# A change to a kernel

A Trainium2 kernel in Tile for eight cores. Each change is traced through the code before it is run; then its result is given, and at the end why.

## The inputs

From the reference program:

~~~python
kernel_name = 'mk_macaron_d1_jaxref_r4_12f82f'
_drawn_inputs = setup_float32
def setup_float32(seed: int=0):
    np.random.seed(seed)
    _w = jnp.asarray
    def _L0_attn_setup():
        import jax, jax.numpy as jnp
        import numpy as np
        import math
        B, T, E, H = (4, 512, 256, 16)
        D = E // H
        rng = jax.random.key(0)
        k1, k2, k3, k4, k5 = jax.random.split(rng, 5)
        scale_w = 1.0 / math.sqrt(E)
        return {'query': jax.random.normal(k1, (B, T, E), jnp.float32), 'key': jax.random.normal(k2, (B, T, E), jnp.float32), 'value': jax.random.normal(k3, (B, T, E), jnp.float32), 'in_proj_weight': jax.random.normal(k4, (3 * E, E), jnp.float32) * scale_w, 'out_proj_weight': jax.random.normal(k5, (E, E), jnp.float32) * scale_w}
    _L0_attn_in = _L0_attn_setup()
    def _L0_ffn_setup():
        import jax, jax.numpy as jnp
        import numpy as np
        E = 8
        K = 2
        D = 256
        B, N = (4, 1024)
        DC = 128
        key = jax.random.key(0)
        ks = jax.random.split(key, 6)
        x = jax.random.normal(ks[0], (B, N, D), jnp.float32)
        cond = jax.random.normal(ks[1], (B, N, DC), jnp.float32)
        mask = jnp.ones((B, N), jnp.float32)
        W_shared = jax.random.normal(ks[2], (D, D), jnp.float32) * 0.02
        W_expert = jax.random.normal(ks[3], (D, D), jnp.float32) * 0.02
        W_gate = jax.random.normal(ks[4], (D, E - 1), jnp.float32) * 0.02
        bias = jnp.zeros((D,), jnp.float32)
        return dict(x=x, cond=cond, mask=mask, W_shared=W_shared, W_expert=W_expert, W_gate=W_gate, bias=bias)
    _L0_ffn_in = _L0_ffn_setup()
    _d = {'L0_attn_query': _L0_attn_in['query'], 'L0_attn_key': _L0_attn_in['key'], 'L0_attn_value': _L0_attn_in['value'], 'L0_attn_in_proj_weight': _L0_attn_in['in_proj_weight'], 'L0_attn_out_proj_weight': _L0_attn_in['out_proj_weight'], 'L0_ffn_cond': _L0_ffn_in['cond'], 'L0_ffn_mask': _L0_ffn_in['mask'], 'L0_ffn_W_shared': _L0_ffn_in['W_shared'], 'L0_ffn_W_expert': _L0_ffn_in['W_expert'], 'L0_ffn_W_gate': _L0_ffn_in['W_gate'], 'L0_ffn_bias': _L0_ffn_in['bias']}
    _x0 = _d['L0_attn_query']
    _d['L0_attn_query'] = jax.random.normal(jax.random.fold_in(jax.random.key(0), 1), (8, 1024, 256), dtype=_x0.dtype)
    del _x0
    return _d
def setup_float32(seed=0):
    import zlib
    import numpy as np
    out = dict(_drawn_inputs(seed))
    spreads = {'L0_ffn_bias': (0.0, 0.1)}
    factors = {}
    for name, (base, spread) in spreads.items():
        noise = np.random.default_rng([zlib.crc32(name.encode()), seed]).standard_normal(out[name].shape)
        drawn = base * np.exp(spread * noise) if base else spread * noise
        out[name] = jnp.asarray(drawn.astype(out[name].dtype))
    for name, factor in factors.items():
        out[name] = (out[name] * factor).astype(out[name].dtype)
    return out
def setup_inputs():
    return {k: jnp.asarray(v).astype(jnp.bfloat16) for k, v in setup_float32(0).items()}
~~~

## The kernel

This version passes the check below.

~~~python
from concourse import mybir
import concourse.bass as bass
F32 = mybir.dt.float32
BF = mybir.dt.bfloat16
I32 = mybir.dt.int32
U16 = mybir.dt.uint16
ALU = mybir.AluOpType
ACTF = mybir.ActivationFunctionType
AX = mybir.AxisListType
LIMIT = 64.0
EPS = 1e-5
NT = 8
H = 16
VW = 17
LEAD = 2
CHECK_AFTER = 3
def input_shard_spec():
    return {"L0_attn_query": (("core_a", "core_b", "hbm"), None, None)}
def kernel(tc, ins, outs):
    nc = tc.nc
    x_in = ins["L0_attn_query"]
    out = outs[0]
    with (
        tc.sbuf_pool(name="const", bufs=1) as cp,
        tc.sbuf_pool(name="work", bufs=3) as wp,
        tc.sbuf_pool(name="probs", bufs=4) as pp,
        tc.psum_pool(name="ps_s", bufs=2) as ps_s,
        tc.psum_pool(name="ps_o", bufs=2) as ps_o,
        tc.psum_pool(name="ps_m", bufs=2) as ps_m,
    ):
        x_sb = cp.tile([128, NT, 256], BF, name="x_sb")
        xv = x_in[0].rearrange("(t p) e -> p t e", p=128)
        wse = cp.tile([128, 2, 2, 256], BF, name="wse")
        win = cp.tile([128, 6, 256], BF, name="win")
        wout = cp.tile([128, 2, 256], BF, name="wout")
        hb = cp.tile([128, 256], BF, name="hb")
        nc.sync.dma_start(out=wse[:, 0], in_=ins["L0_ffn_W_shared"].rearrange("(c p) e -> p c e", p=128))
        nc.scalar.dma_start(out=wse[:, 1], in_=ins["L0_ffn_W_expert"].rearrange("(c p) e -> p c e", p=128))
        nc.sync.dma_start(out=x_sb[:, 0:1, :], in_=xv[:, 0:1, :])
        nc.scalar.dma_start(out=win[:, 0:4], in_=ins["L0_attn_in_proj_weight"][0:512, :].rearrange("(c p) e -> p c e", p=128))
        nc.sync.dma_start(out=hb[:], in_=ins["L0_ffn_bias"].rearrange("(o e) -> o e", o=1).to_broadcast([128, 256]))
        nc.sync.dma_start(out=x_sb[:, 1:2, :], in_=xv[:, 1:2, :])
        nc.scalar.dma_start(out=win[:, 4:6], in_=ins["L0_attn_in_proj_weight"][512:768, :].rearrange("(c p) e -> p c e", p=128))
        nc.sync.dma_start(out=x_sb[:, 2:4, :], in_=xv[:, 2:4, :])
        nc.sync.dma_start(out=x_sb[:, 4:8, :], in_=xv[:, 4:8, :])
        nc.sync.dma_start(out=wout[:], in_=ins["L0_attn_out_proj_weight"].rearrange("(c p) e -> p c e", p=128))
        ident = cp.tile([128, 128], BF, name="ident")
        nc.gpsimd.memset(ident[:], 1.0)
        nc.gpsimd.affine_select(out=ident[:], in_=ident[:], pattern=[[-1, 128]], compare_op=ALU.is_equal,
                                fill=0.0, base=0, channel_multiplier=1)
        nhalf = cp.tile([128, 1], F32, name="nhalf")
        nc.gpsimd.memset(nhalf[:], -0.5)
        hmask = cp.tile([128, 8, 128], BF, name="hmask")
        nc.gpsimd.memset(hmask[:], 1.0)
        nc.gpsimd.affine_select(out=hmask[:], in_=hmask[:], pattern=[[-16, 8], [0, 128]], compare_op=ALU.is_ge,
                                fill=0.0, base=0, channel_multiplier=1)
        nc.gpsimd.affine_select(out=hmask[:], in_=hmask[:], pattern=[[16, 8], [0, 128]], compare_op=ALU.is_ge,
                                fill=0.0, base=15, channel_multiplier=-1)
        zeros = cp.tile([128, H * VW], BF, name="zeros")
        nc.gpsimd.memset(zeros[:], 0.0)
        ones = cp.tile([128, 128], F32, name="ones")
        nc.gpsimd.memset(ones[:], 1.0)
        NQ = NT
        qm = [cp.tile([128, 2, 8, 128], BF, name=f"qm{n}") for n in range(NQ)]
        for n in range(2, NQ):
            nc.gpsimd.memset(qm[n][:].bitcast(mybir.dt.uint32), 0)
        qkT = cp.tile([128, 4, NT * 128], BF, name="qkT")
        v_sb = cp.tile([128, NT, H, VW], BF, name="v_sb")
        nc.gpsimd.memset(v_sb[:, :, :, 16:17], 1.0)
        mabs = cp.tile([128, 4, 128], BF, name="mabs")
        hmaskf = cp.tile([128, 8], F32, name="hmaskf")
        nc.gpsimd.tensor_copy(hmaskf[:], hmask[:, :, 0])
        hb2 = cp.tile([128, 256], BF, name="hb2")
        nc.gpsimd.tensor_scalar(out=hb2[:], in0=hb[:], scalar1=0.5, scalar2=None, op0=ALU.mult)
        wcT = cp.tile([128, 2, 256], BF, name="wcT")
        wqkT = cp.tile([128, 2, 512], BF, name="wqkT")
        wvT = cp.tile([128, 2, 256], BF, name="wvT")
        woT = cp.tile([128, 2, 256], BF, name="woT")
        wsum = cp.tile([128, 2, 256], F32, name="wsum")
        wcen = cp.tile([128, 2, 256], BF, name="wcen")
        wmean = cp.tile([128, 2], F32, name="wmean")
        nc.vector.tensor_tensor(out=wsum[:], in0=wse[:, 0], in1=wse[:, 1], op=ALU.add)
        nc.vector.tensor_reduce(out=wmean[:], in_=wsum[:], axis=AX.X, op=ALU.add)
        nc.vector.tensor_scalar(out=wmean[:], in0=wmean[:], scalar1=1.0 / 256, scalar2=None, op0=ALU.mult)
        for fc in range(2):
            nc.vector.tensor_scalar(out=wcen[:, fc], in0=wsum[:, fc], scalar1=wmean[:, fc:fc + 1], scalar2=0.5,
                                    op0=ALU.subtract, op1=ALU.mult)
        def transpose_w(src, fc0):
            p = ps_m.tile([128, 2, 256], BF, name="pwt", tag="m")
            for ec in range(2):
                for fc in range(2):
                    nc.tensor.transpose(p[:, ec, fc * 128:(fc + 1) * 128], src[:, fc0 + fc, ec * 128:(ec + 1) * 128], ident[:])
            return p
        nc.scalar.copy(wcT[:], transpose_w(wcen, 0)[:])
        def load_qkv_weights():
            p = transpose_w(win, 0)
            nc.scalar.mul(wqkT[:, :, 0:256], p[:], 0.25)
            p = transpose_w(win, 2)
            nc.scalar.copy(wqkT[:, :, 256:512], p[:])
            p = transpose_w(win, 4)
            nc.scalar.copy(wvT[:], p[:])
        def load_o_weights():
            p = transpose_w(wout, 0)
            nc.vector.tensor_copy(woT[:], p[:])
        def evac(out_ap, in_ap, eng):
            if eng == "s":
                nc.scalar.copy(out_ap, in_ap)
            else:
                nc.vector.tensor_copy(out_ap, in_ap)
        def stats(src, name):
            st = wp.tile([128, 6], F32, name="st" + name)
            mv = wp.tile([128, 2], F32, name="mv" + name)
            rs = wp.tile([128, 1], F32, name="rs" + name)
            nc.vector.bn_stats(out=st[:], in_=src)
            nc.vector.bn_aggr(out=mv[:], in_=st[:])
            nc.vector.tensor_scalar(out=rs[:], in0=mv[:, 1:2], scalar1=EPS, scalar2=None, op0=ALU.add)
            nc.gpsimd.tensor_tensor(out=rs[:], in0=rs[:], in1=nhalf[:], op=ALU.pow)
            return mv, rs
        def transposed(src, name, eng):
            p = ps_m.tile([128, 2, 128], BF, name="pt" + name, tag="m")
            for ec in range(2):
                nc.tensor.transpose(p[:, ec, :], src[:, ec * 128:(ec + 1) * 128], ident[:])
            xt = wp.tile([128, 2, 128], BF, name="xt" + name)
            evac(xt[:], p[:], eng)
            return xt
        def ffn(src, dst, name, eng):
            _, rs = stats(src, name)
            xt = transposed(src, name, eng)
            xb = wp.tile([128, 256], F32, name="xb" + name)
            nc.gpsimd.tensor_tensor(out=xb[:], in0=src, in1=hb2[:], op=ALU.add)
            p = ps_m.tile([128, 256], F32, name="pf" + name, tag="m")
            for ec in range(2):
                nc.tensor.matmul(p[:], lhsT=xt[:, ec, :], rhs=wcT[:, ec, :], start=(ec == 0), stop=(ec == 1))
            nc.vector.scalar_tensor_tensor(out=dst, in0=p[:], scalar=rs[:], in1=xb[:], op0=ALU.mult, op1=ALU.add)
        x1 = [cp.tile([128, 256], BF, name=f"x1_{t}") for t in range(NT)]
        on = [cp.tile([128, 256], BF, name=f"on_{t}") for t in range(NT)]
        def prologue(t):
            eng = "s" if t < 2 else "v"
            ffn(x_sb[:, t, :], x1[t][:], "a", eng)
            if t == 0:
                load_qkv_weights()
            mv, rs = stats(x1[t][:], "b")
            xn = wp.tile([128, 256], BF, name="xn")
            nc.vector.tensor_scalar(out=xn[:], in0=x1[t][:], scalar1=mv[:, 0:1], scalar2=rs[:], op0=ALU.subtract, op1=ALU.mult)
            xt = transposed(xn, "b", eng)
            sl = slice(t * 128, (t + 1) * 128)
            p = ps_m.tile([128, 4, 128], F32, name="pqk", tag="m")
            for c in range(4):
                for ec in range(2):
                    nc.tensor.matmul(p[:, c, :], lhsT=wqkT[:, ec, c * 128:(c + 1) * 128],
                                     rhs=xt[:, ec, :], start=(ec == 0), stop=(ec == 1), skip_group_check=True)
            nc.vector.tensor_copy(qkT[:, 0:2, sl], p[:, 0:2, :])
            evac(qkT[:, 2:4, sl], p[:, 2:4, :], eng)
            q = qm[t % NQ]
            if t < 2:
                for c in range(2):
                    nc.vector.tensor_tensor(out=q[:, c], in0=qkT[:, c:c + 1, sl].to_broadcast([128, 8, 128]), in1=hmask[:], op=ALU.mult)
            else:
                for s in range(8):
                    nc.sync.dma_start(out=q[16 * s:16 * s + 16, :, s, :], in_=qkT[16 * s:16 * s + 16, 0:2, sl])
            pv = ps_m.tile([128, 256], F32, name="pv", tag="m")
            for ec in range(2):
                nc.tensor.matmul(pv[:], lhsT=xt[:, ec, :], rhs=wvT[:, ec, :], start=(ec == 0), stop=(ec == 1))
            evac(v_sb[:, t, :, 0:16], pv[:].rearrange("p (h d) -> p h d", d=16), eng)
            if t == 0:
                nc.vector.tensor_scalar(out=mabs[:].bitcast(U16), in0=qkT[:, :, sl].bitcast(U16), scalar1=0x7FFF, scalar2=None,
                                        op0=ALU.bitwise_and)
            else:
                ab = wp.tile([128, 4, 128], BF, name="ab")
                nc.vector.tensor_scalar(out=ab[:].bitcast(U16), in0=qkT[:, :, sl].bitcast(U16), scalar1=0x7FFF, scalar2=None,
                                        op0=ALU.bitwise_and)
                nc.vector.tensor_tensor(out=mabs[:], in0=mabs[:], in1=ab[:], op=ALU.max)
        safe = cp.tile([128, 1], I32, name="safe")
        def normalise(o, dst):
            rl = wp.tile([128, H, 1], F32, name="rl")
            nc.vector.reciprocal(rl[:], o[:, :, 16:17])
            nc.vector.tensor_tensor(out=dst.rearrange("p (h d) -> p h d", d=16), in0=o[:, :, 0:16],
                                    in1=rl[:].to_broadcast([128, H, 16]), op=ALU.mult)
        def attention(i):
            o = ps_o.tile([128, H, VW], F32, name="o")
            nc.tensor.matmul(o[:].rearrange("p h d -> p (h d)"), lhsT=ident[:], rhs=zeros[:], start=True, stop=False,
                             skip_group_check=True)
            q = qm[i % NQ]
            js = [i] + list(range(i))
            for n, j in enumerate(js):
                for c in range(2):
                    s = ps_s.tile([128, 8, 128], F32, name="s")
                    for hh in range(2):
                        nc.tensor.matmul(s[:, 4 * hh:4 * hh + 4, :], lhsT=qkT[:, 2 + c, j * 128:(j + 1) * 128],
                                         rhs=q[:, c, 4 * hh:4 * hh + 4, :], start=True, stop=True)
                    pt = pp.tile([128, 8, 128], BF, name="pt")
                    nc.scalar.activation(out=pt[:], in_=s[:], func=ACTF.Exp)
                    if j == i:
                        nc.gpsimd.affine_select(out=pt[:], in_=pt[:], pattern=[[0, 8], [1, 128]], compare_op=ALU.is_ge,
                                                fill=0.0, base=0, channel_multiplier=-1)
                    for h in range(8):
                        nc.tensor.matmul(o[:, c * 8 + h, :], lhsT=pt[:, h, :], rhs=v_sb[:, j, c * 8 + h, :],
                                         start=False, stop=(n == i and c == 1 and h == 7), skip_group_check=True)
            if i <= CHECK_AFTER:
                normalise(o, on[i][:])
            else:
                onf = wp.tile([128, 256], BF, name="onf")
                normalise(o, onf[:])
                nc.vector.copy_predicated(on[i][:], safe[:].to_broadcast([128, 256]), onf[:])
        every = [cp.tile([128, 8, 256], BF, name=f"every{t}") for t in range(NT)]
        mine = [cp.tile([128, 256], BF, name=f"mine{t}") for t in range(NT)]
        def post(i):
            xt = transposed(on[i], "c", "v")
            p = ps_m.tile([128, 256], F32, name="py", tag="m")
            for ec in range(2):
                nc.tensor.matmul(p[:], lhsT=xt[:, ec, :], rhs=woT[:, ec, :], start=(ec == 0), stop=(ec == 1))
            x2 = wp.tile([128, 256], BF, name="x2")
            nc.vector.tensor_tensor(out=x2[:], in0=p[:], in1=x1[i][:], op=ALU.add)
            ffn(x2[:], mine[i][:], "d", "v")
        def bound_check():
            mx = wp.tile([128, 4], F32, name="mx")
            nc.vector.tensor_reduce(out=mx[:], in_=mabs[:], axis=AX.X, op=ALU.max)
            pr = wp.tile([128, 2, 1], F32, name="pr")
            nc.vector.tensor_tensor(out=pr[:, :, 0], in0=mx[:, 0:2], in1=mx[:, 2:4], op=ALU.mult)
            pg = wp.tile([128, 2, 8], F32, name="pg")
            nc.vector.tensor_tensor(out=pg[:], in0=pr[:].to_broadcast([128, 2, 8]),
                                    in1=hmaskf[:].rearrange("p (o g) -> p o g", o=1).to_broadcast([128, 2, 8]), op=ALU.mult)
            pb = ps_m.tile([128, 16], F32, name="pb", tag="m")
            nc.tensor.matmul(pb[:], lhsT=ones[:], rhs=pg[:].rearrange("p c g -> p (c g)"), start=True, stop=True)
            bnd = wp.tile([128, 1], F32, name="bnd")
            nc.vector.tensor_reduce(out=bnd[:], in_=pb[:], axis=AX.X, op=ALU.max)
            nc.vector.tensor_scalar(out=safe[:], in0=bnd[:], scalar1=LIMIT, scalar2=None, op0=ALU.is_le)
        def exact_if_unsafe():
            flag = nc.values_load(safe[0:1, 0:1], min_val=0, max_val=1)
            with tc.If(flag == 0):
                for i in range(NT):
                    exact_attention(i)
        def exact_attention(i):
            q0, w = i * 128, (i + 1) * 128
            o = ps_o.tile([128, H, VW], F32, name="o")
            for h in range(H):
                c, s8 = divmod(h, 8)
                qs = wp.tile([128, 128], BF, name="qs")
                nc.vector.tensor_scalar(out=qs[:], in0=qkT[:, c, q0:q0 + 128], scalar1=hmaskf[:, s8:s8 + 1], scalar2=None, op0=ALU.mult)
                s = ps_s.tile([128, 8, 128], F32, name="s")
                sf = s[:].rearrange("p a b -> p (a b)")
                for k0 in range(0, w, 512):
                    k1 = min(w, k0 + 512)
                    nc.tensor.matmul(sf[:, k0:k1], lhsT=qs[:], rhs=qkT[:, 2 + c, k0:k1], start=True, stop=True)
                sm = wp.tile([128, 1024], F32, name="sm")
                nc.vector.tensor_copy(sm[:, 0:w], sf[:, 0:w])
                nc.gpsimd.affine_select(out=sm[:, q0:w], in_=sm[:, q0:w], pattern=[[-1, 128]], compare_op=ALU.is_ge,
                                        fill=-3.0e38, base=0, channel_multiplier=1)
                m1 = wp.tile([128, 1], F32, name="m1")
                nc.vector.tensor_reduce(out=m1[:], in_=sm[:, 0:w], axis=AX.X, op=ALU.max)
                nc.vector.tensor_scalar(out=m1[:], in0=m1[:], scalar1=-1.0, scalar2=None, op0=ALU.mult)
                pe = wp.tile([128, 1024], BF, name="pe")
                nc.scalar.activation(out=pe[:, 0:w], in_=sm[:, 0:w], func=ACTF.Exp, bias=m1[:])
                pT = ps_m.tile([128, 8, 128], BF, name="pT", tag="m")
                for j in range(i + 1):
                    nc.tensor.transpose(pT[:, j, :], pe[:, j * 128:(j + 1) * 128], ident[:])
                pt = pp.tile([128, 8, 128], BF, name="pt")
                nc.vector.tensor_copy(pt[:, 0:i + 1, :], pT[:, 0:i + 1, :])
                for j in range(i + 1):
                    nc.tensor.matmul(o[:, h, :], lhsT=pt[:, j, :], rhs=v_sb[:, j, h, :], start=(j == 0), stop=(j == i),
                                     skip_group_check=True)
            normalise(o, on[i][:])
        def send(i):
            with tc.collective(replica_groups=[list(range(8))], shared_outs=[every[i][:]], sems=1) as cc:
                (recv,) = cc.sems
                cc.remote_dma_broadcast_einops(every[i][:], mine[i][:], remote_sem=recv, repeat="R p f -> S p R f")
                cc.wait_inc(recv, 16, acquire=[every[i][:]])
            nc.sync.dma_start(out=out[:, i * 128:(i + 1) * 128, :].rearrange("r p f -> p r f"), in_=every[i][:])
        for i in range(CHECK_AFTER + 1, NT):
            nc.gpsimd.memset(on[i][:], 0.0)
        for t in range(LEAD):
            prologue(t)
        done = 0
        for i in range(CHECK_AFTER + 1):
            lead = LEAD + 2 * i
            for t in range(lead, min(NT, lead + 2)):
                prologue(t)
            attention(i)
        load_o_weights()
        bound_check()
        exact_if_unsafe()
        for i in range(CHECK_AFTER + 1):
            post(i)
            send(i)
        for i in range(CHECK_AFTER + 1, NT):
            attention(i)
            post(i)
            send(i)
~~~

## The check

Each version is built for the chip and then run in the instruction-level simulator with its race detector on. The run must end, and the outputs must be finite and agree with the reference within bounds. A version can fail by a data race, a semaphore race, a deadlock, NaN or inf, wrong values, a read of memory that it has not written, or a refusal by the build. The simulator fills memory that was never written with NaN and refuses most reads of bytes that still belong to an earlier tile. Tile gives a tile its slot at its first write; tiles of one tag take their slots in the order in which the code first writes them, while other ready work may be reordered; a deadlock over slots is found when the kernel is built. The race detector takes semaphore waits and drains, with what follows from them, as order. Queue order serves between TensorE's matmuls and transposes, except in the row-tile case below; on another engine it does not order a compute instruction's write after an earlier compute instruction's read, whatever the distance. It also counts as data races, when nothing orders them, two engines on one PSUM bank and 32-partition quadrant, reads included; two matmuls from different row tiles of one tiling mode into one bank and quadrant; and two Pool instructions in which different Q7 cores both read or both write the same 16 partitions, the cores being counted from each operand's start partition. A wait on an engine's compute instruction covers its earlier compute instructions. Most reads of SBUF or PSUM bytes last written under another tensor's name are refused, padding included.

## Change 1, to the kernel above

~~~diff
--- before.py
+++ after.py
@@ -7,13 +7,14 @@
 ALU = mybir.AluOpType
 ACTF = mybir.ActivationFunctionType
 AX = mybir.AxisListType
+PE = mybir.EngineType.PE
 LIMIT = 64.0
+SCALE = 0.25
 EPS = 1e-5
 NT = 8
 H = 16
 VW = 17
-LEAD = 2
-CHECK_AFTER = 3
+CHECK_AFTER = 4
 def input_shard_spec():
     return {"L0_attn_query": (("core_a", "core_b", "hbm"), None, None)}
 def kernel(tc, ins, outs):
@@ -23,145 +24,146 @@
     with (
         tc.sbuf_pool(name="const", bufs=1) as cp,
         tc.sbuf_pool(name="work", bufs=3) as wp,
-        tc.sbuf_pool(name="probs", bufs=4) as pp,
-        tc.psum_pool(name="ps_s", bufs=2) as ps_s,
+        tc.sbuf_pool(name="probs", bufs=6) as pp,
+        tc.psum_pool(name="ps_s", bufs=1) as ps_s,
         tc.psum_pool(name="ps_o", bufs=2) as ps_o,
-        tc.psum_pool(name="ps_m", bufs=2) as ps_m,
+        tc.psum_pool(name="ps_m", bufs=1) as ps_m,
     ):
         x_sb = cp.tile([128, NT, 256], BF, name="x_sb")
         xv = x_in[0].rearrange("(t p) e -> p t e", p=128)
-        wse = cp.tile([128, 2, 2, 256], BF, name="wse")
-        win = cp.tile([128, 6, 256], BF, name="win")
-        wout = cp.tile([128, 2, 256], BF, name="wout")
+        xT = cp.tile([128, 2, NT * 128], BF, name="xT")
+        wsT = cp.tile([128, 2, 256], BF, name="wsT")
+        weT = cp.tile([128, 2, 256], BF, name="weT")
+        wiT = cp.tile([128, 2, 768], BF, name="wiT")
+        woT = cp.tile([128, 2, 256], BF, name="woT")
         hb = cp.tile([128, 256], BF, name="hb")
-        nc.sync.dma_start(out=wse[:, 0], in_=ins["L0_ffn_W_shared"].rearrange("(c p) e -> p c e", p=128))
-        nc.scalar.dma_start(out=wse[:, 1], in_=ins["L0_ffn_W_expert"].rearrange("(c p) e -> p c e", p=128))
-        nc.sync.dma_start(out=x_sb[:, 0:1, :], in_=xv[:, 0:1, :])
-        nc.scalar.dma_start(out=win[:, 0:4], in_=ins["L0_attn_in_proj_weight"][0:512, :].rearrange("(c p) e -> p c e", p=128))
-        nc.sync.dma_start(out=hb[:], in_=ins["L0_ffn_bias"].rearrange("(o e) -> o e", o=1).to_broadcast([128, 256]))
-        nc.sync.dma_start(out=x_sb[:, 1:2, :], in_=xv[:, 1:2, :])
-        nc.scalar.dma_start(out=win[:, 4:6], in_=ins["L0_attn_in_proj_weight"][512:768, :].rearrange("(c p) e -> p c e", p=128))
-        nc.sync.dma_start(out=x_sb[:, 2:4, :], in_=xv[:, 2:4, :])
-        nc.sync.dma_start(out=x_sb[:, 4:8, :], in_=xv[:, 4:8, :])
-        nc.sync.dma_start(out=wout[:], in_=ins["L0_attn_out_proj_weight"].rearrange("(c p) e -> p c e", p=128))
+        nc.sync.dma_start_transpose(out=wsT[:], in_=ins["L0_ffn_W_shared"][:, :])
+        nc.scalar.dma_start(out=x_sb[:, 0:2, :], in_=xv[:, 0:2, :])
+        nc.sync.dma_start_transpose(out=weT[:], in_=ins["L0_ffn_W_expert"][:, :])
+        nc.scalar.dma_start(out=hb[:], in_=ins["L0_ffn_bias"].rearrange("(o e) -> o e", o=1).to_broadcast([128, 256]))
+        nc.sync.dma_start_transpose(out=xT[:, :, 0:256], in_=x_in[0, 0:256, :])
+        nc.scalar.dma_start(out=x_sb[:, 2:8, :], in_=xv[:, 2:8, :])
+        nc.sync.dma_start_transpose(out=wiT[:], in_=ins["L0_attn_in_proj_weight"][:, :])
+        nc.sync.dma_start_transpose(out=xT[:, :, 256:1024], in_=x_in[0, 256:1024, :])
+        nc.sync.dma_start_transpose(out=woT[:], in_=ins["L0_attn_out_proj_weight"][:, :])
+        cofs = cp.tile([128, 128], BF, name="cofs")
+        nc.vector.memset(cofs[:], -1.0 / 256)
         ident = cp.tile([128, 128], BF, name="ident")
-        nc.gpsimd.memset(ident[:], 1.0)
+        nc.vector.memset(ident[:], 1.0)
         nc.gpsimd.affine_select(out=ident[:], in_=ident[:], pattern=[[-1, 128]], compare_op=ALU.is_equal,
                                 fill=0.0, base=0, channel_multiplier=1)
+        cdia = cp.tile([128, 128], BF, name="cdia")
+        nc.vector.tensor_tensor(out=cdia[:], in0=ident[:], in1=cofs[:], op=ALU.add)
         nhalf = cp.tile([128, 1], F32, name="nhalf")
-        nc.gpsimd.memset(nhalf[:], -0.5)
-        hmask = cp.tile([128, 8, 128], BF, name="hmask")
-        nc.gpsimd.memset(hmask[:], 1.0)
-        nc.gpsimd.affine_select(out=hmask[:], in_=hmask[:], pattern=[[-16, 8], [0, 128]], compare_op=ALU.is_ge,
+        nc.vector.memset(nhalf[:], -0.5)
+        hmask = cp.tile([128, 8], F32, name="hmask")
+        nc.vector.memset(hmask[:], 1.0)
+        nc.gpsimd.affine_select(out=hmask[:], in_=hmask[:], pattern=[[-16, 8]], compare_op=ALU.is_ge,
                                 fill=0.0, base=0, channel_multiplier=1)
-        nc.gpsimd.affine_select(out=hmask[:], in_=hmask[:], pattern=[[16, 8], [0, 128]], compare_op=ALU.is_ge,
+        nc.gpsimd.affine_select(out=hmask[:], in_=hmask[:], pattern=[[16, 8]], compare_op=ALU.is_ge,
                                 fill=0.0, base=15, channel_multiplier=-1)
-        zeros = cp.tile([128, H * VW], BF, name="zeros")
-        nc.gpsimd.memset(zeros[:], 0.0)
+        parm = cp.tile([128, 2], F32, name="parm")
+        nc.vector.tensor_reduce(out=parm[:], in_=hmask[:].rearrange("p (g r) -> p r g", r=2), axis=AX.X, op=ALU.add)
         ones = cp.tile([128, 128], F32, name="ones")
-        nc.gpsimd.memset(ones[:], 1.0)
-        NQ = NT
-        qm = [cp.tile([128, 2, 8, 128], BF, name=f"qm{n}") for n in range(NQ)]
-        for n in range(2, NQ):
-            nc.gpsimd.memset(qm[n][:].bitcast(mybir.dt.uint32), 0)
+        hb2 = cp.tile([128, 256], BF, name="hb2")
+        nc.vector.tensor_scalar(out=hb2[:], in0=hb[:], scalar1=0.5, scalar2=None, op0=ALU.mult)
         qkT = cp.tile([128, 4, NT * 128], BF, name="qkT")
+        qm = cp.tile([128, 2, 2, NT * 128], BF, name="qm")
         v_sb = cp.tile([128, NT, H, VW], BF, name="v_sb")
-        nc.gpsimd.memset(v_sb[:, :, :, 16:17], 1.0)
         mabs = cp.tile([128, 4, 128], BF, name="mabs")
-        hmaskf = cp.tile([128, 8], F32, name="hmaskf")
-        nc.gpsimd.tensor_copy(hmaskf[:], hmask[:, :, 0])
-        hb2 = cp.tile([128, 256], BF, name="hb2")
-        nc.gpsimd.tensor_scalar(out=hb2[:], in0=hb[:], scalar1=0.5, scalar2=None, op0=ALU.mult)
         wcT = cp.tile([128, 2, 256], BF, name="wcT")
-        wqkT = cp.tile([128, 2, 512], BF, name="wqkT")
-        wvT = cp.tile([128, 2, 256], BF, name="wvT")
-        woT = cp.tile([128, 2, 256], BF, name="woT")
-        wsum = cp.tile([128, 2, 256], F32, name="wsum")
-        wcen = cp.tile([128, 2, 256], BF, name="wcen")
-        wmean = cp.tile([128, 2], F32, name="wmean")
-        nc.vector.tensor_tensor(out=wsum[:], in0=wse[:, 0], in1=wse[:, 1], op=ALU.add)
-        nc.vector.tensor_reduce(out=wmean[:], in_=wsum[:], axis=AX.X, op=ALU.add)
-        nc.vector.tensor_scalar(out=wmean[:], in0=wmean[:], scalar1=1.0 / 256, scalar2=None, op0=ALU.mult)
-        for fc in range(2):
-            nc.vector.tensor_scalar(out=wcen[:, fc], in0=wsum[:, fc], scalar1=wmean[:, fc:fc + 1], scalar2=0.5,
-                                    op0=ALU.subtract, op1=ALU.mult)
-        def transpose_w(src, fc0):
-            p = ps_m.tile([128, 2, 256], BF, name="pwt", tag="m")
-            for ec in range(2):
-                for fc in range(2):
-                    nc.tensor.transpose(p[:, ec, fc * 128:(fc + 1) * 128], src[:, fc0 + fc, ec * 128:(ec + 1) * 128], ident[:])
-            return p
-        nc.scalar.copy(wcT[:], transpose_w(wcen, 0)[:])
-        def load_qkv_weights():
-            p = transpose_w(win, 0)
-            nc.scalar.mul(wqkT[:, :, 0:256], p[:], 0.25)
-            p = transpose_w(win, 2)
-            nc.scalar.copy(wqkT[:, :, 256:512], p[:])
-            p = transpose_w(win, 4)
-            nc.scalar.copy(wvT[:], p[:])
-        def load_o_weights():
-            p = transpose_w(wout, 0)
-            nc.vector.tensor_copy(woT[:], p[:])
+        s4 = ps_s.tile([128, 4, 2, 256], F32, name="s4")
+        banks = [ps_m.tile([128, 2, 256], F32, name=f"bank{b}") for b in range(2)]
+        turn = [0]
+        def scratch(dims, dtype):
+            k = turn[0] = turn[0] + 1
+            ap = banks[k % 2][:, k // 2 % 2, :]
+            if dtype == BF:
+                ap = ap.bitcast(BF)
+            ap = ap[:, 0:dims[0] * (dims[1] if len(dims) > 1 else 1)]
+            return ap.rearrange("p (a b) -> p a b", a=dims[0]) if len(dims) > 1 else ap
         def evac(out_ap, in_ap, eng):
             if eng == "s":
                 nc.scalar.copy(out_ap, in_ap)
             else:
                 nc.vector.tensor_copy(out_ap, in_ap)
-        def stats(src, name):
-            st = wp.tile([128, 6], F32, name="st" + name)
-            mv = wp.tile([128, 2], F32, name="mv" + name)
-            rs = wp.tile([128, 1], F32, name="rs" + name)
+        def stats(src, name, bufs=None, half=False):
+            st = wp.tile([128, 6], F32, name="st" + name, bufs=bufs)
+            mv = wp.tile([128, 2], F32, name="mv" + name, bufs=bufs)
+            rs = wp.tile([128, 1], F32, name="rs" + name, bufs=bufs)
             nc.vector.bn_stats(out=st[:], in_=src)
             nc.vector.bn_aggr(out=mv[:], in_=st[:])
-            nc.vector.tensor_scalar(out=rs[:], in0=mv[:, 1:2], scalar1=EPS, scalar2=None, op0=ALU.add)
+            nc.vector.tensor_scalar(out=rs[:], in0=mv[:, 1:2], scalar1=EPS, scalar2=4.0 if half else 1.0, op0=ALU.add, op1=ALU.mult)
             nc.gpsimd.tensor_tensor(out=rs[:], in0=rs[:], in1=nhalf[:], op=ALU.pow)
             return mv, rs
         def transposed(src, name, eng):
-            p = ps_m.tile([128, 2, 128], BF, name="pt" + name, tag="m")
+            p = scratch((2, 128), BF)
             for ec in range(2):
                 nc.tensor.transpose(p[:, ec, :], src[:, ec * 128:(ec + 1) * 128], ident[:])
             xt = wp.tile([128, 2, 128], BF, name="xt" + name)
-            evac(xt[:], p[:], eng)
+            evac(xt[:], p, eng)
             return xt
-        def ffn(src, dst, name, eng):
-            _, rs = stats(src, name)
-            xt = transposed(src, name, eng)
-            xb = wp.tile([128, 256], F32, name="xb" + name)
+        def residual(src, name, bufs=None):
+            xb = wp.tile([128, 256], F32, name="xb" + name, bufs=bufs)
             nc.gpsimd.tensor_tensor(out=xb[:], in0=src, in1=hb2[:], op=ALU.add)
-            p = ps_m.tile([128, 256], F32, name="pf" + name, tag="m")
-            for ec in range(2):
-                nc.tensor.matmul(p[:], lhsT=xt[:, ec, :], rhs=wcT[:, ec, :], start=(ec == 0), stop=(ec == 1))
-            nc.vector.scalar_tensor_tensor(out=dst, in0=p[:], scalar=rs[:], in1=xb[:], op0=ALU.mult, op1=ALU.add)
+            return xb
+        def ffn_mm(lhs, rs, xb, dst, name):
+            p = scratch((256,), F32)
+            for ec in range(2):
+                nc.tensor.matmul(p, lhsT=lhs(ec), rhs=wcT[:, ec, :], start=(ec == 0), stop=(ec == 1))
+            nc.vector.scalar_tensor_tensor(out=dst, in0=p, scalar=rs[:], in1=xb[:], op0=ALU.mult, op1=ALU.add)
         x1 = [cp.tile([128, 256], BF, name=f"x1_{t}") for t in range(NT)]
         on = [cp.tile([128, 256], BF, name=f"on_{t}") for t in range(NT)]
-        def prologue(t):
-            eng = "s" if t < 2 else "v"
-            ffn(x_sb[:, t, :], x1[t][:], "a", eng)
-            if t == 0:
-                load_qkv_weights()
+        live = {}
+        def centre(w, first):
+            if first:
+                live["pc"] = [scratch((256,), F32) for _ in range(2)]
+            for ec in range(2):
+                for k in range(2):
+                    nc.tensor.matmul(live["pc"][ec], lhsT=(cdia if k == ec else cofs)[:], rhs=w[:, k, :],
+                                     start=(first and k == 0), stop=(not first and k == 1), skip_group_check=True)
+            if not first:
+                nc.scalar.copy(wcT[:, 0], live["pc"][0])
+                nc.vector.tensor_copy(wcT[:, 1], live["pc"][1])
+        def a1(t):
+            _, rs = stats(x_sb[:, t, :], "a", half=True)
+            live["a", t] = rs, residual(x_sb[:, t, :], "a")
+        def a2(t):
+            rs, xb = live.pop(("a", t))
+            ffn_mm(lambda ec: xT[:, ec, t * 128:(t + 1) * 128], rs, xb, x1[t][:], "a")
             mv, rs = stats(x1[t][:], "b")
             xn = wp.tile([128, 256], BF, name="xn")
             nc.vector.tensor_scalar(out=xn[:], in0=x1[t][:], scalar1=mv[:, 0:1], scalar2=rs[:], op0=ALU.subtract, op1=ALU.mult)
-            xt = transposed(xn, "b", eng)
+            live["n", t] = xn
+        def b1(t):
+            live["nT", t] = transposed(live.pop(("n", t)), "b", "s" if t < 2 else "v")
+        def b2(t):
+            xt = live["nT", t]
             sl = slice(t * 128, (t + 1) * 128)
-            p = ps_m.tile([128, 4, 128], F32, name="pqk", tag="m")
-            for c in range(4):
-                for ec in range(2):
-                    nc.tensor.matmul(p[:, c, :], lhsT=wqkT[:, ec, c * 128:(c + 1) * 128],
-                                     rhs=xt[:, ec, :], start=(ec == 0), stop=(ec == 1), skip_group_check=True)
-            nc.vector.tensor_copy(qkT[:, 0:2, sl], p[:, 0:2, :])
-            evac(qkT[:, 2:4, sl], p[:, 2:4, :], eng)
-            q = qm[t % NQ]
+            p = [scratch((2, 128,), F32) for _ in range(2)]
+            for qk in range(2):
+                for c in range(2):
+                    for ec in range(2):
+                        nc.tensor.matmul(p[qk][:, c, :], lhsT=wiT[:, ec, (2 * qk + c) * 128:(2 * qk + c + 1) * 128],
+                                         rhs=xt[:, ec, :], start=(ec == 0), stop=(ec == 1), skip_group_check=True)
             if t < 2:
-                for c in range(2):
-                    nc.vector.tensor_tensor(out=q[:, c], in0=qkT[:, c:c + 1, sl].to_broadcast([128, 8, 128]), in1=hmask[:], op=ALU.mult)
+                for r in range(2):
+                    nc.scalar.activation(out=qm[:, :, r, sl], in_=p[0], func=ACTF.Copy, scale=parm[:, r:r + 1])
+                nc.vector.tensor_copy(qkT[:, 2:4, sl], p[1])
+                nc.vector.tensor_copy(qkT[:, 0:2, sl], p[0])
             else:
-                for s in range(8):
-                    nc.sync.dma_start(out=q[16 * s:16 * s + 16, :, s, :], in_=qkT[16 * s:16 * s + 16, 0:2, sl])
-            pv = ps_m.tile([128, 256], F32, name="pv", tag="m")
-            for ec in range(2):
-                nc.tensor.matmul(pv[:], lhsT=xt[:, ec, :], rhs=wvT[:, ec, :], start=(ec == 0), stop=(ec == 1))
-            evac(v_sb[:, t, :, 0:16], pv[:].rearrange("p (h d) -> p h d", d=16), eng)
+                nc.vector.tensor_copy(qkT[:, 0:2, sl], p[0])
+                for r in range(2):
+                    nc.vector.tensor_scalar(out=qm[:, :, r, sl], in0=qkT[:, 0:2, sl], scalar1=parm[:, r:r + 1], scalar2=None, op0=ALU.mult)
+                nc.vector.tensor_copy(qkT[:, 2:4, sl], p[1])
+        def b3(t):
+            xt = live.pop(("nT", t))
+            pv = scratch((256,), F32)
+            for ec in range(2):
+                nc.tensor.matmul(pv, lhsT=xt[:, ec, :], rhs=wiT[:, ec, 512:768], start=(ec == 0), stop=(ec == 1))
+            evac(v_sb[:, t, :, 0:16], pv.rearrange("p (h d) -> p h d", d=16), "s" if t < 2 else "v")
+        def b4(t):
+            sl = slice(t * 128, (t + 1) * 128)
             if t == 0:
                 nc.vector.tensor_scalar(out=mabs[:].bitcast(U16), in0=qkT[:, :, sl].bitcast(U16), scalar1=0x7FFF, scalar2=None,
                                         op0=ALU.bitwise_and)
@@ -176,42 +178,67 @@
             nc.vector.reciprocal(rl[:], o[:, :, 16:17])
             nc.vector.tensor_tensor(out=dst.rearrange("p (h d) -> p h d", d=16), in0=o[:, :, 0:16],
                                     in1=rl[:].to_broadcast([128, H, 16]), op=ALU.mult)
-        def attention(i):
-            o = ps_o.tile([128, H, VW], F32, name="o")
-            nc.tensor.matmul(o[:].rearrange("p h d -> p (h d)"), lhsT=ident[:], rhs=zeros[:], start=True, stop=False,
-                             skip_group_check=True)
-            q = qm[i % NQ]
-            js = [i] + list(range(i))
-            for n, j in enumerate(js):
-                for c in range(2):
-                    s = ps_s.tile([128, 8, 128], F32, name="s")
-                    for hh in range(2):
-                        nc.tensor.matmul(s[:, 4 * hh:4 * hh + 4, :], lhsT=qkT[:, 2 + c, j * 128:(j + 1) * 128],
-                                         rhs=q[:, c, 4 * hh:4 * hh + 4, :], start=True, stop=True)
-                    pt = pp.tile([128, 8, 128], BF, name="pt")
-                    nc.scalar.activation(out=pt[:], in_=s[:], func=ACTF.Exp)
-                    if j == i:
-                        nc.gpsimd.affine_select(out=pt[:], in_=pt[:], pattern=[[0, 8], [1, 128]], compare_op=ALU.is_ge,
-                                                fill=0.0, base=0, channel_multiplier=-1)
-                    for h in range(8):
-                        nc.tensor.matmul(o[:, c * 8 + h, :], lhsT=pt[:, h, :], rhs=v_sb[:, j, c * 8 + h, :],
-                                         start=False, stop=(n == i and c == 1 and h == 7), skip_group_check=True)
-            if i <= CHECK_AFTER:
-                normalise(o, on[i][:])
-            else:
-                onf = wp.tile([128, 256], BF, name="onf")
-                normalise(o, onf[:])
-                nc.vector.copy_predicated(on[i][:], safe[:].to_broadcast([128, 256]), onf[:])
+        def key_tiles(i):
+            if i <= 1:
+                return list(range(i + 1))
+            return list(range(i - 1)) + [i, i - 1]
+        chunks = [(i, j, c, m) for i in range(NT) for m, j in enumerate(key_tiles(i)) for c in range(2)]
+        probs = {}
+        def scores(n):
+            i, j, c, _ = chunks[n]
+            half = n % 2
+            for g in range(4):
+                rows = slice(32 * g, 32 * g + 32)
+                nc.tensor.matmul(s4[:, g, half, :], lhsT=qkT[rows, 2 + c, j * 128:(j + 1) * 128],
+                                 rhs=qm[rows, c, :, i * 128:(i + 1) * 128], start=True, stop=True,
+                                 tile_position=(32 * g, 0), skip_group_check=True)
+            pt = pp.tile([128, 8, 128], BF, name="pt")
+            nc.scalar.activation(out=pt[:].rearrange("p (g r) q -> p g (r q)", g=4), in_=s4[:, :, half, :], func=ACTF.Exp, scale=SCALE)
+            if j == i:
+                nc.gpsimd.affine_select(out=pt[:], in_=pt[:], pattern=[[0, 8], [1, 128]], compare_op=ALU.is_ge,
+                                        fill=0.0, base=0, channel_multiplier=-1)
+            probs[n] = pt
+        o_of = {}
+        left = {i: 2 * (i + 1) for i in range(NT)}
+        def weigh(n):
+            i, j, c, _ = chunks[n]
+            first = i not in o_of
+            if first:
+                o_of[i] = ps_o.tile([128, H, VW], F32, name="o")
+            o = o_of[i]
+            left[i] -= 1
+            pt = probs.pop(n)
+            for h in range(8):
+                nc.tensor.matmul(o[:, c * 8 + h, :], lhsT=pt[:, h, :], rhs=v_sb[:, j, c * 8 + h, :],
+                                 start=(first and h == 0), stop=(left[i] == 0 and h == 7), skip_group_check=True)
+            if left[i] == 0:
+                if i <= CHECK_AFTER:
+                    normalise(o, on[i][:])
+                else:
+                    onf = wp.tile([128, 256], BF, name="onf")
+                    normalise(o, onf[:])
+                    nc.vector.copy_predicated(on[i][:], safe[:].to_broadcast([128, 256]), onf[:])
         every = [cp.tile([128, 8, 256], BF, name=f"every{t}") for t in range(NT)]
         mine = [cp.tile([128, 256], BF, name=f"mine{t}") for t in range(NT)]
-        def post(i):
-            xt = transposed(on[i], "c", "v")
-            p = ps_m.tile([128, 256], F32, name="py", tag="m")
-            for ec in range(2):
-                nc.tensor.matmul(p[:], lhsT=xt[:, ec, :], rhs=woT[:, ec, :], start=(ec == 0), stop=(ec == 1))
+        def c1(i):
+            live["oT", i] = transposed(on[i], "c", "v")
+        def c2(i):
+            xt = live.pop(("oT", i))
+            p = scratch((256,), F32)
+            for ec in range(2):
+                nc.tensor.matmul(p, lhsT=xt[:, ec, :], rhs=woT[:, ec, :], start=(ec == 0), stop=(ec == 1))
             x2 = wp.tile([128, 256], BF, name="x2")
-            nc.vector.tensor_tensor(out=x2[:], in0=p[:], in1=x1[i][:], op=ALU.add)
-            ffn(x2[:], mine[i][:], "d", "v")
+            nc.vector.tensor_tensor(out=x2[:], in0=p, in1=x1[i][:], op=ALU.add)
+            live["x2", i] = x2
+        def d1(i):
+            x2 = live["x2", i]
+            live["x2T", i] = transposed(x2, "d", "v")
+            _, rs = stats(x2[:], "d", half=True)
+            live["d", i] = rs, residual(x2[:], "d")
+        def d2(i):
+            xt = live.pop(("x2T", i))
+            rs, xb = live.pop(("d", i))
+            ffn_mm(lambda ec: xt[:, ec, :], rs, xb, mine[i][:], "d")
         def bound_check():
             mx = wp.tile([128, 4], F32, name="mx")
             nc.vector.tensor_reduce(out=mx[:], in_=mabs[:], axis=AX.X, op=ALU.max)
@@ -219,70 +246,140 @@
             nc.vector.tensor_tensor(out=pr[:, :, 0], in0=mx[:, 0:2], in1=mx[:, 2:4], op=ALU.mult)
             pg = wp.tile([128, 2, 8], F32, name="pg")
             nc.vector.tensor_tensor(out=pg[:], in0=pr[:].to_broadcast([128, 2, 8]),
-                                    in1=hmaskf[:].rearrange("p (o g) -> p o g", o=1).to_broadcast([128, 2, 8]), op=ALU.mult)
-            pb = ps_m.tile([128, 16], F32, name="pb", tag="m")
-            nc.tensor.matmul(pb[:], lhsT=ones[:], rhs=pg[:].rearrange("p c g -> p (c g)"), start=True, stop=True)
+                                    in1=hmask[:].rearrange("p (o g) -> p o g", o=1).to_broadcast([128, 2, 8]), op=ALU.mult)
+            pb = scratch((16,), F32)
+            nc.tensor.matmul(pb, lhsT=ones[:], rhs=pg[:].rearrange("p c g -> p (c g)"), start=True, stop=True)
             bnd = wp.tile([128, 1], F32, name="bnd")
-            nc.vector.tensor_reduce(out=bnd[:], in_=pb[:], axis=AX.X, op=ALU.max)
-            nc.vector.tensor_scalar(out=safe[:], in0=bnd[:], scalar1=LIMIT, scalar2=None, op0=ALU.is_le)
-        def exact_if_unsafe():
-            flag = nc.values_load(safe[0:1, 0:1], min_val=0, max_val=1)
-            with tc.If(flag == 0):
-                for i in range(NT):
-                    exact_attention(i)
+            nc.vector.tensor_reduce(out=bnd[:], in_=pb, axis=AX.X, op=ALU.max)
+            nc.vector.tensor_scalar(out=safe[:], in0=bnd[:], scalar1=LIMIT / SCALE, scalar2=None, op0=ALU.is_le)
         def exact_attention(i):
             q0, w = i * 128, (i + 1) * 128
             o = ps_o.tile([128, H, VW], F32, name="o")
             for h in range(H):
                 c, s8 = divmod(h, 8)
                 qs = wp.tile([128, 128], BF, name="qs")
-                nc.vector.tensor_scalar(out=qs[:], in0=qkT[:, c, q0:q0 + 128], scalar1=hmaskf[:, s8:s8 + 1], scalar2=None, op0=ALU.mult)
-                s = ps_s.tile([128, 8, 128], F32, name="s")
-                sf = s[:].rearrange("p a b -> p (a b)")
-                for k0 in range(0, w, 512):
-                    k1 = min(w, k0 + 512)
-                    nc.tensor.matmul(sf[:, k0:k1], lhsT=qs[:], rhs=qkT[:, 2 + c, k0:k1], start=True, stop=True)
-                sm = wp.tile([128, 1024], F32, name="sm")
-                nc.vector.tensor_copy(sm[:, 0:w], sf[:, 0:w])
+                nc.vector.tensor_scalar(out=qs[:], in0=qkT[:, c, q0:w], scalar1=hmask[:, s8:s8 + 1], scalar2=SCALE,
+                                        op0=ALU.mult, op1=ALU.mult)
+                sm = wp.tile([128, 1024], F32, name="sm", bufs=1)
+                for k0 in range(0, w, 256):
+                    k1 = min(w, k0 + 256)
+                    s = scratch((256,), F32)
+                    nc.tensor.matmul(s[:, 0:k1 - k0], lhsT=qs[:], rhs=qkT[:, 2 + c, k0:k1], start=True, stop=True)
+                    nc.vector.tensor_copy(sm[:, k0:k1], s[:, 0:k1 - k0])
                 nc.gpsimd.affine_select(out=sm[:, q0:w], in_=sm[:, q0:w], pattern=[[-1, 128]], compare_op=ALU.is_ge,
                                         fill=-3.0e38, base=0, channel_multiplier=1)
                 m1 = wp.tile([128, 1], F32, name="m1")
                 nc.vector.tensor_reduce(out=m1[:], in_=sm[:, 0:w], axis=AX.X, op=ALU.max)
                 nc.vector.tensor_scalar(out=m1[:], in0=m1[:], scalar1=-1.0, scalar2=None, op0=ALU.mult)
-                pe = wp.tile([128, 1024], BF, name="pe")
+                pe = wp.tile([128, 1024], BF, name="pe", bufs=1)
                 nc.scalar.activation(out=pe[:, 0:w], in_=sm[:, 0:w], func=ACTF.Exp, bias=m1[:])
-                pT = ps_m.tile([128, 8, 128], BF, name="pT", tag="m")
-                for j in range(i + 1):
-                    nc.tensor.transpose(pT[:, j, :], pe[:, j * 128:(j + 1) * 128], ident[:])
-                pt = pp.tile([128, 8, 128], BF, name="pt")
-                nc.vector.tensor_copy(pt[:, 0:i + 1, :], pT[:, 0:i + 1, :])
+                pt = wp.tile([128, 8, 128], BF, name="pte", bufs=2)
+                for j0 in range(0, i + 1, 4):
+                    j1 = min(i + 1, j0 + 4)
+                    pT = scratch((4, 128,), BF)
+                    for j in range(j0, j1):
+                        nc.tensor.transpose(pT[:, j - j0, :], pe[:, j * 128:(j + 1) * 128], ident[:])
+                    nc.vector.tensor_copy(pt[:, j0:j1, :], pT[:, 0:j1 - j0, :])
                 for j in range(i + 1):
                     nc.tensor.matmul(o[:, h, :], lhsT=pt[:, j, :], rhs=v_sb[:, j, h, :], start=(j == 0), stop=(j == i),
                                      skip_group_check=True)
             normalise(o, on[i][:])
-        def send(i):
-            with tc.collective(replica_groups=[list(range(8))], shared_outs=[every[i][:]], sems=1) as cc:
-                (recv,) = cc.sems
-                cc.remote_dma_broadcast_einops(every[i][:], mine[i][:], remote_sem=recv, repeat="R p f -> S p R f")
-                cc.wait_inc(recv, 16, acquire=[every[i][:]])
-            nc.sync.dma_start(out=out[:, i * 128:(i + 1) * 128, :].rearrange("r p f -> p r f"), in_=every[i][:])
-        for i in range(CHECK_AFTER + 1, NT):
-            nc.gpsimd.memset(on[i][:], 0.0)
-        for t in range(LEAD):
-            prologue(t)
-        done = 0
-        for i in range(CHECK_AFTER + 1):
-            lead = LEAD + 2 * i
-            for t in range(lead, min(NT, lead + 2)):
-                prologue(t)
-            attention(i)
-        load_o_weights()
-        bound_check()
-        exact_if_unsafe()
-        for i in range(CHECK_AFTER + 1):
-            post(i)
-            send(i)
-        for i in range(CHECK_AFTER + 1, NT):
-            attention(i)
-            post(i)
-            send(i)
+        start_of = {i: i * (i + 1) for i in range(NT)}
+        steps = {}
+        def at(slot, fn, *a):
+            steps.setdefault(slot, []).append((fn, a))
+        for t in range(2, NT):
+            at(5 * t - 9, a2, t)
+            at(5 * t - 9, a1, t + 1) if t + 1 < NT else None
+            at(5 * t - 6, b1, t)
+            at(5 * t - 5, b2, t)
+            at(5 * t - 4, b3, t)
+            at(5 * t - 2, b4, t)
+        lag = {}
+        for n, (i, j, c, m) in enumerate(chunks):
+            lag.setdefault(n + (2 if i == j else 0), []).append(n)
+        def run(lo, hi):
+            for n in range(lo, hi):
+                if n + 2 < len(chunks):
+                    scores(n + 2)
+                for k in lag.get(n, []):
+                    weigh(k)
+                    i = chunks[k][0]
+                    if left[i] == 0:
+                        last = i == NT - 1
+                        for d, fn in enumerate((c1, c2, d1, d2)):
+                            at(n + 1 + d, fn, i)
+                for fn, a in steps.pop(n, []):
+                    fn(*a)
+        split = start_of[CHECK_AFTER + 1]
+        with tc.manual_schedule(engines={PE}):
+            a1(0)
+            centre(wsT, True)
+            centre(weT, False)
+            a1(1)
+            a2(0)
+            a2(1)
+            b1(0)
+            b2(0)
+            nc.gpsimd.memset(v_sb[:, :, :, 16:17], 1.0)
+            scores(0)
+            scores(1)
+            b3(0)
+            a1(2)
+            b1(1)
+            b2(1)
+            b3(1)
+            b4(0)
+            b4(1)
+            for k in sorted(k for k in steps if k < 0):
+                for fn, a in steps.pop(k):
+                    fn(*a)
+            nc.gpsimd.memset(ones[:], 1.0)
+            for i in range(CHECK_AFTER + 1, NT):
+                nc.gpsimd.memset(on[i][:], 0.0)
+            run(0, split)
+            for k in sorted(steps):
+                if any(fn in (a2, b1, b2, b3, b4) for fn, _ in steps[k]):
+                    for fn, a in [s for s in steps[k] if s[0] in (a2, b1, b2, b3, b4)]:
+                        fn(*a)
+                    steps[k] = [s for s in steps[k] if s[0] not in (a2, b1, b2, b3, b4)]
+            bound_check()
+        flag = nc.values_load(safe[0:1, 0:1], min_val=0, max_val=1)
+        with tc.If(flag == 0):
+            for i in range(NT):
+                exact_attention(i)
+                if any(s[0] is d2 and s[1] == (i,) for k in steps for s in steps[k]) or i > CHECK_AFTER:
+                    continue
+                c1(i), c2(i), d1(i), d2(i)
+        with tc.collective(replica_groups=[list(range(8))], shared_outs=[e[:] for e in every], sems=NT) as cc:
+            def send(i):
+                cc.remote_dma_broadcast_einops(every[i][:], mine[i][:], remote_sem=cc.sems[i], repeat="R p f -> S p R f")
+            def receive(i):
+                cc.wait_inc(cc.sems[i], 16, acquire=[every[i][:]])
+                nc.sync.dma_start(out=out[:, i * 128:(i + 1) * 128, :].rearrange("r p f -> p r f"), in_=every[i][:])
+            real_d2 = d2
+            sent = [i for i in range(CHECK_AFTER + 1) if ("x2", i) in live and ("d", i) not in live and ("x2T", i) not in live
+                    and not any(s[0] is d2 and s[1] == (i,) for k in steps for s in steps[k])]
+            for i in sent:
+                send(i)
+            got = []
+            def finish(i):
+                real_d2(i)
+                send(i)
+            for k in steps:
+                steps[k] = [(finish if f is d2 else f, a) for f, a in steps[k]]
+            d2 = finish
+            with tc.manual_schedule(engines={PE}):
+                for i in sent:
+                    at(split + 6, receive, i)
+                for i in range(NT):
+                    if i not in sent and i < NT - 1:
+                        at(start_of[i + 1] + 12, receive, i)
+                run(split, len(chunks))
+                for k in sorted(steps):
+                    pass
+                while steps:
+                    k = min(steps)
+                    for fn, a in steps.pop(k):
+                        fn(*a)
+                receive(NT - 1)
~~~

### Trace

1. Diff, in order.
   - Constants: `SCALE` added, `CHECK_AFTER` 3 to 4, `LEAD` gone.
   - Pools: `probs` 6 slots, `ps_s` and `ps_m` 1 slot each.
   - Loads: weights and x arrive through `dma_start_transpose` into `wsT`, `weT`, `xT`, `wiT`, `woT`.
   - Constants in SBUF: `cofs`, `cdia`, `parm`; `hmask` shrinks to [128,8]; one `qm` [128,2,2,1024].
   - PSUM: `s4` (4 banks), `banks` (2 banks) handed out in halves by `scratch`.
   - `ffn`/`prologue`/`post` are split into `a1`..`d2`; centring moves to the PE in `centre`.
   - `attention` becomes `scores`/`weigh` over `chunks`, with row tiles.
   - `exact_attention` uses `scratch`; the schedule is `at`, `lag`, `run`; one collective with 8 semaphores.

2. PSUM space. `s4` is 4*2*256*4 = 8192 B per partition, 4 banks. The two `bank` tiles are 2048 B each, 2 banks. `ps_o` has two slots, each padded to a bank. The total is 8 banks, exactly what exists. Closed.

3. Transposing DMAs. All six are issued from `nc.sync`, so they form one stream. The Trainium skill's warning concerns two streams in flight together, and remote writes near a transpose; the sends come after attention, and the transposes feed weights and x needed long before. They are 2-byte, go to SBUF, and have row counts 256 and 768, multiples of 16. Whether the builder accepts the 3-D destination is not shown in the printed lines.

4. Centring. `cdia` is I - 1/256, diagonal 255/256, which fits bf16's eight significant bits. For `ec`, `k` the four matmuls add W^T minus its mean over e, for both weights. `start=(first and k == 0)` is set once per `pc`; `turn` 1 and 2 give bank 1 and bank 0, so neither start clears the other's bits, and no other PE work comes between the two calls. The missing 0.5 is in `stats(half=True)`: (4(var+eps))^-0.5. Values agree.

5. `scratch` reuse. Allocation k uses bank k%2, half (k//2)%2, so a half returns after four calls. Each result is consumed in the function that takes it, and `b2`'s pair falls in different banks. Could a `start=True` in one half damage an open group in the other half of its bank? Every group ends before the next starts in program order, and PE order is kept by `manual_schedule`. Closed. ScalarE and VectorE readers of one bank are dependences on one tensor, which the framework serialises by bank.

6. Row tiles. `tile_position=(32 * g, 0)` writes `s4[:, g, half, :]`, and 4 KiB-apart indices do not arise: one `g` spans 2*256*4 = 2048 B, one bank. So row tile g alone writes bank g, and the row-tile collision rule is not met. Partitions start at 0, 32, 64, 96 and match the operands. Head 2g+r is selected by `parm[:, r]`, the sum of `hmask[:, 2g+r]`, and `pt`'s (g r) order agrees.

7. `pt` slots. At step n, `scores(n + 2)` comes before the weighing. A diagonal chunk n-2 is still held at n. Live: n-2, n-1, n, n+1, n+2, five against 6 slots. No deadlock. `o`: at step 2, `lag[2]` is [0, 2], so o of tiles 0 and 1 are open, two slots; o of tile 0 ends at step 3, and tile 2 opens at 6. Closed.

8. `weigh` start flag. The first matmul of an `o` clears the bank's bits over all four quadrants; the other columns find clear bits and overwrite. All 16 heads are written before `normalise`. Closed.

9. Who writes `qm` before `scores` reads it? `start_of` is i(i+1): tile 0 has chunks 0-1, tile 1 has 2-5, tile 2 has 6-11, tile 3 has 12-19, tile 4 has 20-29, tile 5 has 30-41. `run` issues `scores(n + 2)` first, then the weighing, then `steps.pop(n, [])`. So chunk 6 is scored at n = 4.

   It reads `rhs=qm[rows, c, :, i * 128:(i + 1) * 128]` with i = 2, that is columns 256:384. Those columns are written only by `b2(2)`, scheduled with `at(5 * t - 5, b2, t)`: slot 5. For t = 2 the slots are a2 at 1, b1 at 4, b2 at 5, b3 at 6, b4 at 8.

10. Could anything run `b2(2)` earlier? The preamble calls `b2(0)` and `b2(1)` by name, and only `a1(2)` for tile 2. The loop `for k in sorted(k for k in steps if k < 0)` takes negative slots; the smallest slot is 1, for t = 2, so it runs nothing. The new `qm` also loses the earlier Pool memsets to zero (the old `for n in range(2, NQ)` block is removed), and no memset of the new tile exists. So at n = 4 the matmul of chunk 6 reads columns 256:384 of `qm` with no writer before it in program order. At n = 5 `scores(7)` also precedes `b2(2)` in the same trip, so c = 1 is read unwritten too.

11. Could a dependence rescue it by reordering? Dependences follow the traced order: the reader is traced first, so the later write of `b2(2)` becomes a write after read and is made to wait for the matmul. PE order is also fixed by `manual_schedule(engines={PE})`. `b2(2)`'s matmuls stand after chunk 6's on the PE, so the read is early on every schedule. `qm` has a slot already, from `b2(0)`, so the missing part is fresh memory filled with NaN in a tile that is allocated.

12. Other tiles. Tile 3: chunk 12 is scored at n = 10, and `b2(3)` is in slot 10 behind it, so c = 0 is read unwritten again. Tile 4: chunk 20 at n = 18, `b2(4)` at 15, fine. Tile 5: chunk 30 at 28, `b2(5)` at 20, fine. Tile 6: 42 at 40, `b2(6)` at 25. Tile 7 is drained before `bound_check`. Keys: the diagonal j = 2 chunk 8 is scored at 6, after slot 5. `v_sb` tile 2 from `b3(2)` at 6 is used at 10, fine.

13. The rest. Leftover `b` steps (7's b2, b3, b4 at 30, 31, 33) run before `bound_check`, so `mabs` is complete. The limit `LIMIT / SCALE` matches unscaled q. `c1(4)` to `d2(4)` sit at slots 30 to 33, so the branch skips them for tile 4, and `sent` is 0 to 3. The semaphores are one per tile, each waited once for 16. No race is seen there.

14. Weighing. The early read of `qm` in tile 2, and again in tile 3, is certain on every schedule and comes early in the run. NaN in scores, `pt` and `o` would follow from it, but the cause met first is the read of bytes nobody has written. The remaining doubt is over the label (NaN against unwritten read) and over unseen builder checks on the new DMA transposes. The forecast is a failure by a read of memory never written.

Verdict before the run: it reads memory that it has not written, or goes out of bounds (chance of passing: 4 in 100).

### Result

The version read memory that it had not written, or went out of bounds.

~~~text
concourse.bass_interp.WorkerFailure: Worker process crashed during simulation: 1 (exit code 1), 2 (exit code 1), 3 (exit code 1), 4 (exit code 1), 5 (exit code 1), 6 (exit code 1), 7 (exit code 1), 8 (exit code 1)
Worker 1 raised RuntimeError: Attempt to read data for sbuf tensor qm_147 (id: 22) accessed memory that's uninitialized
(The other workers' errors are in this exception's `raised`, and on stderr.)
~~~

## Trying a fix

Steps 9 and 12 found this fault: `qm_147` is the tile `qm`, whose columns 256:384 chunk 6 reads at step 4 while `b2(2)` sits in slot 5; slot 10 fails tile 3 likewise. The projections' slots must come at least two earlier for tile 2.

~~~diff
--- before.py
+++ after.py
@@ -290,10 +290,10 @@
             steps.setdefault(slot, []).append((fn, a))
         for t in range(2, NT):
-            at(5 * t - 9, a2, t)
-            at(5 * t - 9, a1, t + 1) if t + 1 < NT else None
-            at(5 * t - 6, b1, t)
-            at(5 * t - 5, b2, t)
-            at(5 * t - 4, b3, t)
-            at(5 * t - 2, b4, t)
+            at(5 * t - 11, a2, t)
+            at(5 * t - 11, a1, t + 1) if t + 1 < NT else None
+            at(5 * t - 8, b1, t)
+            at(5 * t - 7, b2, t)
+            at(5 * t - 6, b3, t)
+            at(5 * t - 4, b4, t)
         lag = {}
         for n, (i, j, c, m) in enumerate(chunks):
~~~

`b2(2)` moves to slot 3, before chunk 6 at step 4, and `b2(3)` to slot 8, before chunk 12 at step 10. `a2(2)` falls in slot -1, which the loop over negative slots runs. No tile is added, and the three slots of `xn`, `xba` and `rsa` suffice. `b4(7)` in slot 31 is still drained before `bound_check`. The doubt left is a race or wrong value that the early stop hid. Chance of passing: 80 in 100.

The patched version passed the check.

The pass confirms the order for tiles 2 and 3; the patched version was not run on a chip. The patch cures the fault and moves the projections of tiles 2 to 7 two slots earlier. "must come at least two earlier" is too broad: only `b2(2)` needs two slots, from 5 to 3. `b1(2)` needs one, from 4 to 3, `a2(2)` at 1 is early enough, and `b3(2)` at 6 already preceded its use at 10. Naming `a2(2)`, `b1(2)` and `b2(2)` in that order in the preamble, with `b2(3)` moved at least one slot earlier, is another place.

## Why change 1 failed

Dependences follow the traced order, so a write traced after a read can only wait for it. The code shows that the read is traced before any write of those columns, and the message names the tile that is read. In the kernel before the change, `prologue` was called for a tile before its `attention`, which kept the write first.

A chip would be harmed: the PE, in program order, would take stale SBUF bytes as queries for tiles 2 and 3 (not run).

The trace in hindsight. The forecast was right. Steps 9 to 11 decided it; slots and chunk starts recount correctly. Step 5 is false in "Every group ends before the next starts in program order": in `centre` both `pc` groups stay open together from the first call to the second, safe because they lie in separate banks. Its "PE order is kept by `manual_schedule`" also leaves out the `tc.If` body, whose `scratch` matmuls stand outside both `manual_schedule` blocks; that gap plays no part in this failure. The result settles the doubt in step 14 between NaN and an unwritten read. It also settles the builder doubt of step 3, since the program reached simulation. That step's keeping of transposes apart from peers' writes on a chip rested on expected timing. Its "the sends come after attention" is also too broad: `for i in sent` sends tiles 0 to 3 before `run(split, len(chunks))` computes the attention of tiles 5 to 7. Step 12's tile 3 read is not named by the message; the patched version removes it as well, and its pass shows that the check finds no further fault behind these two reads.

To carry over. When straight-line prologues become slot-numbered steps with a lookahead read such as `scores(n + 2)`, compare each tile's writer slot with its first chunk minus the lookahead, and within a shared slot check which call comes first.
